# A change to a kernel

A Trainium2 kernel in raw Bass. Each change is traced through the code before it is run; then its result is given, and at the end why.

## The inputs

The reference program's inputs, by name, type and shape:

~~~text
x: float32 [8, 128, 128]
cond_1024: float32 [8, 128]
fside_Bx1x1024x16_0: float32 [8, 1, 128, 16]
L0_cond_router_W: float32 [256, 8]
L0_cond_router_bias: float32 [8]
L0_cond_w1: float32 [128, 256]
L0_cond_w3: float32 [128, 256]
L0_cond_w2: float32 [256, 128]
L0_cond_W1e: float32 [8, 128, 128]
L0_cond_W2e: float32 [8, 128, 128]
L0_ffn_router_w: float32 [8, 128]
L0_ffn_w1: float32 [128, 1536]
L0_ffn_w2: float32 [1536, 128]
L1_cond_W_z: float32 [128, 128]
L1_cond_U_z: float32 [128, 128]
L1_cond_C_z: float32 [128, 128]
L1_cond_b_z: float32 [128]
L1_cond_W_r: float32 [128, 128]
L1_cond_U_r: float32 [128, 128]
L1_cond_C_r: float32 [128, 128]
L1_cond_b_r: float32 [128]
L1_cond_W: float32 [128, 128]
L1_cond_U: float32 [128, 128]
L1_cond_C: float32 [128, 128]
L1_cond_b: float32 [128]
L1_ffn_W1: float32 [8, 128, 512]
L1_ffn_b1: float32 [8, 512]
L1_ffn_W2: float32 [8, 512, 128]
L1_ffn_b2: float32 [8, 128]
L1_ffn_gate_w: float32 [128, 8]
L1_ffn_gate_b: float32 [8]
L1_ffn_temperature: float32 []
L2_cond_W: float32 [128, 128]
L2_cond_fc_bias: float32 [128]
L2_ffn_gate_w: float32 [128, 8]
L2_ffn_gate_b: float32 [8]
L2_ffn_w1: float32 [8, 128, 512]
L2_ffn_b1: float32 [8, 512]
L2_ffn_w2: float32 [8, 512, 128]
L2_ffn_b2: float32 [8, 128]
L3_cond_Wx: float32 [128, 128]
L3_cond_Wh: float32 [128, 128]
L3_cond_b: float32 [128]
L3_ffn_P_w: float32 [64, 128]
L3_ffn_U1: float32 [12, 64]
L3_ffn_U2: float32 [12, 64]
L3_ffn_U3: float32 [12, 64]
L3_ffn_W1: float32 [12, 512, 128]
L3_ffn_W2: float32 [12, 128, 512]
L3_ffn_b2: float32 [12, 128]
~~~

## The kernel

This version passes the check below. Parts that the changes do not touch are left out, as marked.

~~~python
from contextlib import ExitStack
import concourse.bass as bass
from concourse import mybir
F32 = mybir.dt.float32
F32R = mybir.dt.float32r
ALU = mybir.AluOpType
ACT = mybir.ActivationFunctionType
AX = mybir.AxisListType
P = 128
B, T, D = 8, 128, 128
CT = 32
CHUNKS = T // CT
N = CT * B
# ... lines 14 to 17 left out
F = 512
# ... lines 19 to 26 left out
HALF = CT // 2
# ... lines 28 to 39 left out
def layer_units(stream, k, first=0, last=LU):
    return [(stream, i, k) for i in range(first, last)]
UNITS = L0_UNITS[:-HOLD] + layer_units("A", 0) + L0_UNITS[-HOLD:]
UNITS += layer_units("B", 0, 0, LU - HOLD)
for k in range(1, CHUNKS):
    UNITS += layer_units("A", k) + layer_units("B", k - 1, LU - HOLD)
    UNITS += layer_units("B", k, 0, LU - HOLD if k < CHUNKS - 1 else LU)
SLOTS = len(UNITS) + 2
AT = {u: n for n, u in enumerate(UNITS)}
A_START = AT["A", 0, 0]
C3 = AT["A", 0, CHUNKS - 1]
# ... lines 51 to 56 stand in the diff
SETS = {0: 2, 4: 2, 8: 2, 12: 1, 14: 1}
SET_ENDS = [i + 2 * experts - 1 for i, experts in SETS.items()]
SET_EXPERTS = {i + 2 * experts - 1: experts for i, experts in SETS.items()}
RNN_AGAIN = AT["B", LU - 1, CHUNKS - 2] + 4
def unit(n):
    return UNITS[n] if 0 <= n < len(UNITS) else ("", 0, 0)
def fills_y(u):
    return u[0] in "CFcf" and u[:2] != ("C", 0) or u[0] in "AB" and u[1] in SET_ENDS
DOWNS = [n for n, u in enumerate(UNITS) if fills_y(u)]
def filled_by(stream, i, k):
    return DOWNS.index(AT[stream, min(end for end in SET_ENDS if end >= i), k])
def gru_steps(n):
    if n >= A_START:
        return [n - A_START + CT] if n - A_START < (CHUNKS - 1) * CT else []
    return []
GATES = {step * 4 * (A_START - GRU_SLOT) // CT: step for step in range(CT)}
def beat(n, quarter):
    if not GRU_SLOT <= n < A_START:
# ... lines 75 to 80 stand in the diff
    if C3 <= n < C3 + CT // 2:
        return [CT + 2 * (n - C3), CT + 2 * (n - C3) + 1]
    if RNN_AGAIN <= n < len(UNITS):
        return [2 * (CT + n - RNN_AGAIN), 2 * (CT + n - RNN_AGAIN) + 1]
    return []
def rnn_place(step):
    return at((N if step // CT % 2 == 0 else 0) + step % CT * B, B)
RNN_L3 = 2 * (CT + len(UNITS) - RNN_AGAIN)
L3_SCORE, L3_DW = [C3 + i for i in (5, 13)]
W2_SLOTS = [C3 + CT // 2 + i for i in (-4, -3, -2, -1, 6, 7, 8, 9, 10, 11, 12, 13)]
# ... lines 91 to 97 left out
def x_mid(n):
    names = [(name, unit(n - lag)[2]) for name, lag, place in (
        ("c_half", 4, ("c", 2)), ("f_half", 4, ("f", 2)), ("logits_half", 5, ("c", 2)),
# ... lines 101 to 119 left out
def m_of(*name):
    return M_PRO + X.index(name)
# ... lines 122 to 126 left out
def at(start, n):
    return slice(start, start + n)
# ... lines 129 to 134 left out
        self.engine, self.sem, self.n = engine, sem, 0
# ... lines 136 to 139 left out
def adaln_ffn_program(nc, a, out):
    with ExitStack() as ctx:
        def sb(name, shape, dtype=F32, scope=ctx):
            return scope.enter_context(nc.sbuf_tensor(name, shape, dtype))
# ... lines 144 to 150 left out
        sel_pair = sb("sel_pair", [P, N], F32R)
        rank_mask = sb("rank_mask", [P, B])
        earlier = sb("earlier", [P, E3, E3])
# ... lines 154 to 169 left out
        with ExitStack() as first:
            ones_row = sb("ones_row", [1, P], scope=first)
            cond = sb("cond", [B, D], scope=first)
            cond_tok = sb("cond_tok", [D, P], scope=first)
            l3_u_in = sb("l3_u_in", [NR3 * E3, DA], scope=first)
            l3_uT = sb("l3_uT", [DA, NR3 * E3], scope=first)
            l0_rw = sb("l0_rw", [P, 2, E], scope=first)
        product = sb("product", [P, 2 * N])
        h3 = sb("h3", [P, B + T * B])
        xT = h3[:, B:]
        x3 = sb("x3", [P, T * B])
        x_in = x3[:, :].rearrange("p (b d) -> p b d", b=B)
        x1 = sb("x1", [P, T * B])
# ... lines 183 to 193 left out
        pairT = sb("pairT", [P, 3 * B])
        blend = sb("blend", [P, 4 * B])
        cand_keep = sb("cand_keep", [P, 4 * B])
        update, minus_kept = [t[:, :].rearrange("p (b four) -> p four b", four=4)[:, i, :]
                              for t, i in ((blend, 1), (cand_keep, 2))]
# ... lines 199 to 224 left out
        with ExitStack() as early:
# ... lines 226 to 236 left out
            gru_w = sb("gru_w", [P, 3, D], scope=early)
# ... lines 238 to 265 left out
        comb_x = sb("comb_x", [P, T * B // P * E])
# ... lines 267 to 275 left out
        pair_w = sb("pair_w", [P, 4 * D], F32R)
# ... lines 277 to 279 left out
        def mix_places(l, c):
            if (l, c) == (0, 0):
                places = (x3[:, 0:2 * N], 2), (x3[:, 2 * N:], 2), (l3_cmp_a[:, 0:3 * N], 3), (z1m, 1)
            elif (l, c) == (1, CHUNKS - 1):
                places = (x1[:, 0:2 * N], 2), (h_gru[:, 0:2 * N], 2), (z1m_c0[:, :], 2), (x1[:, at(2 * N, N)], 1), (flat(acc_b), 1)
            elif l == 0:
# ... lines 286 to 294 left out
        MIXES = [(0, 0)] + [m for c in range(1, CHUNKS) for m in ((1, c - 1), (0, c))] + [(1, CHUNKS - 1)]
        def mix_loads(l, c, group):
            done = [len(mix_places(*m)) for m in MIXES[:MIXES.index((l, c)) + 1]]
            return len(done) if group < 2 else sum(n - 2 for n in done)
# ... lines 299 to 302 left out
        ZR = psum("ZR")
        HH = psum("HH")
# ... lines 305 to 315 left out
        m_full, m_free = sem("m_full"), sem("m_free")
# ... lines 317 to 320 left out
        gru_zr, gru_gates, gru_rh = sem("gru_zr"), sem("gru_gates"), sem("gru_rh")
        gru_seeds = sem("gru_seeds")
        gru_hh, gru_cand, gru_h, gru_kept = sem("gru_hh"), sem("gru_cand"), sem("gru_h"), sem("gru_kept")
        l1_split, z_scaled, pre_full, l2_gelu = sem("l1_split"), sem("z_scaled"), sem("pre_full"), sem("l2_gelu")
        pair_turned = sem("pair_turned")
# ... lines 326 to 343 left out
        first_loads = [
            (cond[:, :], a["cond_1024"]),
            (rows[:, 0:E], a["L0_cond_router_bias"].unsqueeze(0)),
            (rows[:, E:2 * E], a["L1_ffn_gate_b"].unsqueeze(0)),
            (rows[:, 2 * E:3 * E], a["L2_ffn_gate_b"].unsqueeze(0)),
            (rows[:, 3 * E:], a["L1_ffn_temperature"].unsqueeze(0)),
# ... lines 350 to 352 left out
        small_loads = [
# ... lines 354 to 358 left out
            (pair_bias[:, 0:D], a["L1_cond_b_z"].unsqueeze(0).to_broadcast([40, D])),
            (pair_bias[:, D:2 * D], a["L1_cond_b_r"].unsqueeze(0).to_broadcast([40, D])),
            (pair_bias[:, 2 * D:3 * D], a["L1_cond_b"].unsqueeze(0).to_broadcast([40, D])),
            (pair_bias[:, 3 * D:], a["L2_cond_fc_bias"].unsqueeze(0).to_broadcast([40, D])),
# ... lines 363 to 375 left out
        late_loads = [(gru_w[:, g, :], a["L1_cond_W" + suffix]) for g, suffix in enumerate(("_z", "_r", ""))]
        late_loads += [(gru_u[:, g, :], a["L1_cond_U" + suffix]) for g, suffix in enumerate(("_z", "_r", ""))]
        late_loads += [
            (gate_w[:, 0, :], a["L1_ffn_gate_w"]),
            (gate_w[:, 1, :], a["L2_ffn_gate_w"]),
            (rnn_b[:, :], a["L3_cond_b"].unsqueeze(1)),
# ... lines 382 to 388 left out
        def bank_of(*name):
            return M[m_of(*name) % 2]
        block = ctx.enter_context(nc.Block())
        @block.sync
        def _(sp):
            x_by_step = a["x"].rearrange("b t d -> t b d")
            sp.dma_start(x_in[0:CT, :, :], x_by_step[0:CT, :, :]).then_inc(ld_x[0], 16)
            sp.dma_start(x_in[CT:T, :, :], x_by_step[CT:T, :, :]).then_inc(ld_x[1], 16)
# ... lines 397 to 411 left out
            for half, t in enumerate((l1_dn_first, l1_dn_last)):
# ... lines 413 to 428 left out
            def store_mix(l, c):
                done = MIXES.index((l, c)) + 1
                sp.wait_ge(mix_ready, done)
                for b in range(P // 32):
                    sp.dma_start(dmix[done - 1, :, :, at(b * 32, 32)].rearrange("i e t -> (i e) t"),
                                 mix_turned[at(b * 32, TILES * E), :]).then_inc(mix_stored, 16)
            def load_mix(l, c, pieces=range(E)):
                done = MIXES.index((l, c)) + 1
                sp.wait_ge(mix_stored, 16 * (P // 32) * done)
                e = 0
                for piece, (place, experts) in enumerate(mix_places(l, c)):
                    if piece in pieces:
                        sp.dma_start(place.rearrange("p (i n) -> p i n", i=TILES),
                                     dmix[done - 1, :, at(e, experts), :].rearrange("i e n -> i (e n)").unsqueeze(0)
                                     .to_broadcast([P, TILES, experts * P])).then_inc(mix_loaded[min(piece, 2)], 16)
                    e += experts
            def load_w2(third, first):
                for b in range(W2_LOADS):
                    sp.wait_ge(u_full, first + b)
# ... lines 448 to 450 left out
            for n in range(A_START, C3 + LU):
# ... lines 452 to 454 left out
                for l, stream in enumerate("AB"):
# ... lines 456 to 463 left out
            def load_spread(c):
# ... lines 465 to 470 left out
                sp.dma_start(l3_bc[:, :, :].rearrange("p e n -> p (e n)"),
                             dw1[c, :, :, :].rearrange("i e n -> (i e n)").unsqueeze(0).to_broadcast([P, N * E3])).then_inc(dw_loaded, 16)
# ... lines 473 to 492 left out
        def _(pool):
# ... lines 494 to 504 left out
            own(pool.memset(sel_pair[:, :].bitcast(F32), 0.0))
            pool.memset(pair_w[:, :].bitcast(F32), 0.0).then_inc(zeros, 1)
# ... lines 507 to 511 left out
            pair = sel_pair[:, :].rearrange("p (t b) -> p t b", b=B)
# ... lines 513 to 529 left out
            g = T * B // P - TILES
# ... lines 531 to 533 left out
            own(nc.gpsimd.tensor_tensor(out=least, in0=least, in1=earlier[:, 0:E, 0:E].unsqueeze(1).to_broadcast([P, g, E, E]),
# ... lines 535 to 539 left out
            pool.wait_ge(m_free, m_of("mid", 1) + 1)
            pool.wait_ge(zeros, 3)
            own(nc.gpsimd.tensor_tensor(out=pair_bias[:, 3 * D:], in0=pair_bias[:, 3 * D:], in1=cond_pair[:, :], op=ALU.add))
            own(nc.gpsimd.tensor_copy(pair_w[0:40, :], pair_bias[:, :]))
            nc.gpsimd.tensor_tensor(out=pair_w[32:40, :], in0=pair_bias[32:40, :], in1=pair_w[32:40, :],
# ... lines 545 to 575 left out
        def _(sc):
            sc.dma_start(l0_w13[:, 0, :], a["L0_cond_w1"]).then_inc(ld_w13[0], 16)
            sc.dma_start(l0_w13[:, 1, :], a["L0_cond_w3"]).then_inc(ld_w13[1], 16)
            sc.wait_ge(ident_made, 1)
            nc.scalar.activation(table[:, :], ident[:, 0:1], ACT.Tanh)
            def load_small(loads):
                for dst, src in loads:
                    sc.dma_start(dst, src).then_inc(ld_small, 16)
            sc.wait_ge(zeros, 1)
            load_small(small_loads[:9])
            def sigmoid_c():
                sc.wait_ge(m_free, M_PRO)
                nc.scalar.activation(sig_a[:, 0:T * B // P * E], score[:, 0:T * B // P * E], ACT.Sigmoid).then_inc(l0_sig, 1)
            def mid_copies(n):
                if n == MID_SLOT + 1:
                    m = bank_of("mid", 0)
                    sc.wait_ge(m_full, m_of("mid", 0) + 1)
                    sc.wait_ge(m_free, m_of("mid", 0))
                    nc.scalar.activation(l2_uT[:, :], m[:, 0:P], ACT.Copy)
                    nc.scalar.activation(l2_wT[:, :], m[:, P:2 * P], ACT.Copy).then_inc(m_free, 1)
                if n == MID_SLOT + 2:
                    m = bank_of("mid", 2)
                    sc.wait_ge(m_full, m_of("mid", 2) + 1)
                    sc.wait_ge(m_free, m_of("mid", 1) + 1)
                    nc.scalar.activation(b1T[:, :], m[:, 0:2 * E * Q], ACT.Copy)
                    nc.scalar.activation(b2T[:, :], m[:, at(2 * E * Q, 2 * E)], ACT.Copy)
                    nc.scalar.activation(l3_uT[:, :], m[0:DA, 256:256 + NR3 * E3], ACT.Copy).then_inc(m_free, 1)
                if n == MID_SLOT + 5:
                    sc.wait_ge(m_full, m_of("mid", 3) + 1)
                    sc.wait_ge(m_free, m_of("mid", 3))
                    nc.scalar.activation(pairT[:, :], bank_of("mid", 3)[:, at(64, 3 * B)], ACT.Copy).then_inc(pair_turned, 1)
                    nc.scalar.activation(l3_sT[:, :], bank_of("mid", 3)[:, 0:NR3 * E3], ACT.Copy).then_inc(m_free, 1)
            def gru_gates_of(step):
                sc.wait_ge(gru_zr, 2 * step + 1)
# ... lines 610 to 623 stand in the diff
                                     bias=rnn_b[:, 0:1]).then_inc(rnn_h, 1)
            def hidden(n):
                stream, i, k = unit(n)
                if (stream, i) == ("C", 1) or not stream:
                    return
                sc.wait_ge(u_full, n + 1)
                if (stream, i) in (("C", 0), ("c", 0)):
                    cols = slice(0, N if stream == "c" else 512)
                    nc.scalar.activation(act[:, cols], U[n % 2][:, cols], ACT.Tanh, scale=0.5).then_inc(e_full, 1)
                elif stream in "Cc":
                    nc.scalar.activation(gated[:, n % 4, :], U[n % 2][:, :], ACT.Gelu).then_inc(ga_full, 1)
                elif stream == "f":
                    if (i, k) == (0, 0):
                        sc.wait_ge(ranked_c, 1)
                    nc.scalar.activation(relu[:, (3 * k + i) % 2, :], U[n % 2][:, :], ACT.Relu).then_inc(relu_done, 1)
                elif stream == "F":
                    nc.scalar.activation(relu[:, i % 2, :], U[n % 2][:, :], ACT.Relu).then_inc(relu_done, 1)
                else:
                    for h in range(2):
                        col = (stream == "B") * E * Q + 2 * i + h
                        last = nc.scalar.activation(gated[:, n % 4, h * N:(h + 1) * N], U[n % 2][:, h * N:(h + 1) * N],
                                                    ACT.Gelu, bias=b1T[:, col:col + 1])
                    last.then_inc(ga_full, 1)
            def square_l0(n):
                stream, i, k = unit(n)
                if stream in ("F", "f"):
                    done = k * 6 + i if stream == "F" else 3 * k + i
                    sc.wait_ge(relu_done, done + 1)
                    nc.scalar.activation(gated[:, n % 4, :], relu[:, done % 2, :], ACT.Square).then_inc(ga_full, 1)
            def sigmoid_l0(n):
                if n in SIG_SLOT[:2]:
                    sc.wait_ge(m_free, m_of("logits_half", SIG_SLOT.index(n)) + 1)
                    nc.scalar.activation(sig_a[:, 0:E], score[:, 0:E], ACT.Sigmoid).then_inc(l0_sig, 1)
                elif n in SIG_SLOT:
                    sc.wait_ge(m_free, m_of("logits", SIG_SLOT.index(n) - 1) + 1)
                    nc.scalar.activation(sig_a[:, 0:TILES * E], score[:, 0:TILES * E], ACT.Sigmoid).then_inc(l0_sig, 1)
            def table_of(func):
                nc.scalar.activation(table[:, :], ident[:, 0:1], func)
            def softmax_tanh(count, n, r=R12):
                sc.wait_ge(soft_gap, count)
                nc.scalar.activation(r[1][:, 0:n], r[5][:, 0:n], ACT.Tanh, scale=0.5).then_inc(soft_tanh, 1)
            def routing(n):
                for l, stream in enumerate("AB"):
# ... lines 667 to 670 left out
            def l2_input(n):
                if unit(n - 4)[:2] == ("A", LU - 1):
                    k = unit(n - 4)[2]
                    sc.wait_ge(pre_full, k + 1)
                    nc.scalar.activation(l2_in[:, :], bank_of("zp", k)[:, 0:N], ACT.Gelu).then_inc(l2_gelu, 1)
            def scaled_first_high(j):
                sc.wait_ge(weighted_full, j + 1)
                sc.wait_ge(u_full, AT["B", 2 * j + 1, CHUNKS - 1] + 1)
                nc.scalar.activation(scaled[0][:, 2 * j:2 * j + 2, :].rearrange("p e n -> p (e n)"), l3_weighted[:, j % 2, :],
                                     ACT.Copy).then_inc(scaled_hi, 1)
            def l3_high(n):
                if n - 1 in AHEAD:
                    scaled_first_high(AHEAD.index(n - 1))
                if n in W1_SLOTS:
                    e = W1_SLOTS.index(n)
                    sc.wait_ge(w1_turned, e + 1)
                    nc.scalar.activation(l3_up[0][:, e, :], l3_up_turned[:, e, :], ACT.Copy).then_inc(w1_hi, 1)
                if n - 1 in W2_SLOTS:
                    e = W2_SLOTS.index(n - 1)
                    sc.wait_ge(w2_turned, e + 1)
                    nc.scalar.activation(l3_dn[0][:, e, :, :], l3_dn_turned[:, e, :, :], ACT.Copy).then_inc(w2_hi, 1)
            for n in range(A_START):
                for quarter in range(4):
                    gates, cand_step = beat(n, quarter)
                    if gates is not None:
# ... lines 696 to 701 stand in the diff
                    if quarter == 1 and n - 1 == SIG_LATE:
                        square_l0(n - 1)
                    if quarter == 0 and n == SIG_SLOT[3]:
                        sigmoid_l0(n)
                    if quarter == 0 and n in (GRU_SLOT - 1, GELU_AGAIN):
                        table_of(ACT.Gelu)
                    if quarter == 2 and n == SIG_LATE:
                        table_of(ACT.Sigmoid)
                    if quarter == 0:
                        mid_copies(n)
                    if quarter == 2 and n != SIG_LATE:
                        hidden(n)
                    if quarter == 3 and n == 0:
                        load_small(small_loads[9:])
                    if quarter == 3 and n == 0:
                        sigmoid_c()
                    if quarter == 3 and n not in (SIG_LATE, SIG_SLOT[3]):
# ... lines 719 to 726 stand in the diff
                    gru_gates_of(step)
                    l3_high(n - 1)
                    for early in [r for r in rnn if r < CT]:
                        rnn_step(early)
                    gru_cand_of(step)
                for step in [r for r in rnn[:1] if r >= CT]:
                    rnn_step(step)
                l2_input(n)
                hidden(n)
# ... lines 736 to 747 left out
            def scaled_high(c, j):
                sc.wait_ge(weighted_full, c * (E3 // 2) + j + 1)
                nc.scalar.activation(scaled[0][:, 2 * j:2 * j + 2, :].rearrange("p e n -> p (e n)"), weighted[:, j % 2, :],
                                     ACT.Copy).then_inc(scaled_hi, 1)
            def l3(c, step, route_next):
                for half in range(2):
# ... lines 754 to 757 left out
                    sc.wait_ge(u_full, U0_L3 + c * 2 + half + 1)
                    sc.wait_ge(y_full, Y0_L3 + c * Y_L3)
                    nc.scalar.activation(gated[:, half, :], U[half][:, :], ACT.Gelu).then_inc(l3_hid, 1)
                    sc.wait_ge(l3_hid, 2 * c + half + 1)
                    nc.scalar.activation(hid3[0][:, half, :], gated[:, half, :], ACT.Copy).then_inc(l3_hid_hi, 1)
# ... lines 763 to 770 left out
            def rnn_rest(step):
                if step < T:
# ... lines 773 to 777 left out
            sc.wait_ge(y_free, Y0_L3 + CHUNKS * Y_L3 + 1)
            for b in range(P // CT // 2, P // CT):
                sc.dma_start(out[(TILES - 1) * (P // CT) + b, T - CT:T, :],
                             acc_a[b * CT:(b + 1) * CT, TILES - 1, :]).then_inc(out_last, 16)
        @block.vector
        def _(dve):
# ... lines 784 to 795 left out
            def over(t, g, n):
                return t[:, 0:g].unsqueeze(2).to_broadcast([P, g, n])
            def by_tile(bank):
                return bank[:, 0:TILES * D].rearrange("p (i d) -> p i d", i=TILES)
            def pairs(t, g, n):
                return t[:, 0:g * n * n].rearrange("p (g a b) -> p g a b", g=g, a=n)
            def not_less(scores, g, n, least):
                s = grp(scores, g, n)
                return tt(pairs(least, g, n), s.unsqueeze(2).to_broadcast([P, g, n, n]),
                          s.unsqueeze(3).to_broadcast([P, g, n, n]), ALU.is_ge)
            def rank_compare(scores, g, n, room, parts=range(3)):
# ... lines 807 to 809 left out
                if 1 in parts:
                    own(tt(least, least, earlier[:, 0:n, 0:n].unsqueeze(1).to_broadcast([P, g, n, n]), ALU.mult))
                if 2 in parts:
                    own(tt(both, least, least.rearrange("p g a b -> p g b a"), ALU.subtract))
            def rank_mask_top(g, n, room, r=R12, parts=range(2)):
# ... lines 815 to 818 left out
                if 1 in parts:
                    own(tt(grp(mask, g, n), grp(rank, g, n), limit.unsqueeze(1).to_broadcast([P, g, n]), ALU.is_lt))
# ... lines 821 to 846 left out
            def gru_reset(step):
                h = h_of(step - 1)
                dve.wait_ge(gru_gates, 2 * step + 1)
                if step:
                    dve.wait_ge(gru_h, step)
                stt(rh[:, :], reset[:, :], 1.0, h, ALU.add, ALU.mult).then_inc(gru_rh, 1)
                dve.wait_ge(gru_gates, 2 * step + 2)
                stt(minus_kept, update, 1.0, h, ALU.subtract, ALU.mult).then_inc(gru_kept, 1)
            def gru_update(step):
                dve.wait_ge(gru_cand, step + 1)
# ... lines 857 to 868 stand in the diff
                half = step % CT == CT - 1
                if half:
                    dve.wait_ge(gru_h, step + 1)
                src = h_states[:, at(half * (N // 2), N // 2)]
                cols = at(half * (N // 2), N // 2)
                v.tensor_copy(l1_x[:, cols], src).then_inc(l1_split, 1)
            def x_part(i, steps):
                return v.tensor_copy(xT.rearrange("d (t b) -> d b t", b=B)[:, at(4 * i, 4), steps],
                                     Y[i][:, :].rearrange("d (b t) -> d b t", b=4)[:, :, steps])
            dve.wait_ge(x_turned, 1)
            v.tensor_copy(xT[:, 0:N].rearrange("d (t b) -> d b t", b=B),
                          ZR[:, 0:N].rearrange("d (b t) -> d b t", b=B)).then_inc(x_first, 1)
            for i in range(2):
                dve.wait_ge(x_turned, i + 2)
                x_part(i, at(CT, T - CT)).then_inc(x_rest, 1)
            dve.wait_ge(consts, 4)
            for first, n, chosen in ((0, E, 2), (E, E3, 3)):
                limit = limits[:, at(first, n)]
# ... lines 887 to 890 left out
            v.tensor_copy(cond_tok[:, :].rearrange("d (t b) -> d t b", b=B),
                          condT[:, :].unsqueeze(1).to_broadcast([P, P // B, B])).then_inc(set_up, 1)
            own(v.tensor_copy(bc[:, :], M[0][:, B:B + 3 * E + 1]))
            v.tensor_copy(l0f_rw[:, :], M[0][:, 64:64 + E]).then_inc(m_free, 1)
            own(v.reciprocal(inv_temp[:, :], bc[:, 3 * E:]))
            v.tensor_copy(h3[:, 0:B], condT[:, :]).then_inc(set_up, 1)
            GX = T * B // P
            SX = GX * E
            def scores_c():
                dve.wait_ge(m_full, M_PRO)
                own(v.tensor_copy(okay[:, :], M[1][:, SX:SX + E]))
                tt(grp(score, GX, E), grp(M[1], GX, E), okay[:, :].unsqueeze(1).to_broadcast([P, GX, E]), ALU.add).then_inc(m_free, 1)
            def route_c(tiles, parts):
# ... lines 904 to 907 left out
                if 0 in parts:
                    dve.wait_ge(l0_sig, 1)
                    own(tt(grp(gap, GX, E), grp(sig_a, GX, E), bc[:, 0:E].unsqueeze(1).to_broadcast([P, GX, E]), ALU.add))
# ... lines 911 to 934 left out
            def add_expert(j, pieces, part, acc, comb, first=False):
# ... lines 936 to 940 left out
                if first and part < TILES:
# ... lines 942 to 947 left out
                elif part % TILES == TILES - 1:
                    own(ins)
            def add_half(j, t, experts, part, acc, comb, first=False):
# ... lines 951 to 955 left out
                if first and part == 0:
# ... lines 957 to 975 left out
            def finish(n):
                stream, i, k = unit(n)
                done = gated_by_silu(unit(n))
                if (stream, i) in (("C", 0), ("c", 0)):
                    cols = slice(0, N if stream == "c" else 512)
                    dve.wait_ge(e_full, done)
                    stt(silu[:, cols], act[:, cols], 1.0, U[n % 2][:, cols], ALU.add, ALU.mult).then_inc(silu_done, 1)
                if (stream, i) == ("c", 0):
                    dve.wait_ge(silu_done, done)
                    stt(gated[:, n % 4, 0:N], silu[:, 0:N], 0.5, U[n % 2][:, N:], ALU.mult, ALU.mult).then_inc(gd_full, 1)
                if (stream, i) == ("C", 1):
                    dve.wait_ge(u_full, n + 1)
                    dve.wait_ge(silu_done, done)
                    stt(gated[:, n % 4, :], silu[:, :], 0.5, U[n % 2][:, :], ALU.mult, ALU.mult).then_inc(gd_full, 1)
            def add_l0(n, part):
# ... lines 991 to 1011 left out
                elif stream == "C":
                    experts = [(c, t, k * TILES + t, 2 * (i - 2) + e2) for c, e2, t in PAIR]
                    add_expert(j, experts, part, acc_a, comb_x)
                elif i < 2:
                    add_expert(j, [(c, t, t, 2 * i + e2) for c, e2, t in PAIR], part, acc_b, comb_f[k % 2], i == 0)
                elif part < TILES:
                    add_expert(j, [(t * D, t, t, 2 + i) for t in range(TILES)], part, acc_b, comb_f[k % 2])
            def taken(*name):
                dve.wait_ge(m_full, m_of(*name) + 1)
                return bank_of(*name)
            def later_set_up():
                m = taken("mid", 1)
                dve.wait_ge(m_free, m_of("mid", 0) + 1)
                tt(pair_bias[:, 0:3 * D], pair_bias[:, 0:3 * D], m[0:40, 0:3 * D], ALU.add).then_inc(m_free, 1)
            def take_sums(n):
# ... lines 1027 to 1030 left out
                if (stream, i, k) == ("c", 2, 1):
                    dve.wait_ge(m_free, m_of("mid", 2) + 1)
                if (stream, i, k) == ("f", 2, 0):
                    dve.wait_ge(m_free, m_of("mid", 3) + 1)
                if (stream, i) == ("c", 2):
                    ts(c0[0][:, half], taken("c_half", k)[:, 0:P], 1.0 / 3.0, ALU.mult).then_inc(m_free, 1)
                if (stream, i) == ("f", 2):
                    tt(x1[:, half], xT[:, half], taken("f_half", k)[:, 0:P], ALU.add).then_inc(m_free, 1)
                if (stream, i) == ("C", 5):
                    ts(c0[k % 2][:, :], taken("c", k)[:, 0:N], 1.0 / 3.0, ALU.mult).then_inc(m_free, 1)
                if (stream, i) == ("F", 5):
                    tt(x1[:, at(k * N, N)], xT[:, at(k * N, N)], taken("f", k)[:, 0:N], ALU.add).then_inc(m_free, 1)
                stream, i, k = unit(n - 5)
                if (stream, i) == ("C", 5):
                    v.tensor_copy(score[:, 0:S], taken("logits", k)[:, 0:S]).then_inc(m_free, 1)
                if (stream, i) == ("c", 2):
                    v.tensor_copy(score[:, 0:E], taken("logits_half", k)[:, 0:E]).then_inc(m_free, 1)
# ... lines 1048 to 1069 left out
            def route_f_quarter(n, quarter):
                for i, slot in enumerate(SIG_SLOT):
                    place = 4 * (n - slot - 1) + quarter - 1
# ... lines 1073 to 1084 left out
            def weigh(n):
                stream, i, k = unit(n)
                l, j, first = int(stream == "B"), DOWNS.index(n), i // 2 + 1 - SET_EXPERTS[i]
                if first <= 4:
                    dve.wait_ge(mix_loaded[first // 2], 16 * mix_loads(l, k, first // 2))
                dve.wait_ge(y_full, j + 1)
                for e in range(SET_EXPERTS[i]):
                    by_tile = [t[:, at(e * N, N)].rearrange("p (i t) -> p i t", i=TILES) for t in (product, Y[j % 2])]
                    last = stt(by_tile[0], by_tile[1], b2T[:, at(l * E + first + e, 1)],
                               mix_of(l, k, first + e, 1)[:, 0, :, :], ALU.add, ALU.mult)
                last.then_inc(y_free, 1)
                dve.wait_ge(y_free, j + 1)
            def add_weighed(n, part):
                stream, i, k = unit(n)
                l, x = int(stream == "B"), chunk_of(x1, k)
# ... lines 1100 to 1117 left out
            def routing_scores(l, k):
                bank = taken(f"logits{l}", k)
                tt(grp(score, TILES, E), grp(bank, TILES, E),
                   bc[:, (1 + l) * E:(2 + l) * E].unsqueeze(1).to_broadcast([P, TILES, E]), ALU.add).then_inc(m_free, 1)
                dve.wait_ge(m_free, m_of(f"logits{l}", k) + 1)
# ... lines 1123 to 1125 left out
            def layer_sums(n):
                stream, i, k = unit(n - 3)
                if (stream, i) == ("A", LU - 1):
                    tt(z1m[:, :].rearrange("p (t b) -> p t b", b=B), taken("zp", k)[:, N:].rearrange("p (t b) -> p t b", b=B),
                       rank_mask[:, 0:B].unsqueeze(1).to_broadcast([P, CT, B]), ALU.mult).then_inc(z_scaled, 1)
                stream, i, k = unit(n - 4)
                if (stream, i) == ("A", LU - 1):
                    dve.wait_ge(l2_gelu, k + 1)
                    v.tensor_copy(l2_x[:, :], l2_in[:, :]).then_inc(m_free, 1)
            def turn_weights(weights, turned, on_groups):
                own(v.transpose(turned[:, :, :].rearrange("p i t -> p (i t)"), weights.rearrange("p i t -> p (i t)")))
                return tt(on_groups[:, :].rearrange("p (i b t) -> p i b t", i=TILES, t=32),
                          turned[:, :, :].unsqueeze(2).to_broadcast([P, TILES, P // 32, 32]),
                          group_mask[:, :].unsqueeze(1).unsqueeze(3).to_broadcast([P, TILES, P // 32, 32]), ALU.mult)
            def turn_mix(l, k):
                done = MIXES.index((l, k))
                dve.wait_ge(comb_ready, routed(l, k))
                if done:
                    dve.wait_ge(mix_stored, 16 * (P // 32) * done)
                v.transpose(mix_turned[:, :], mix[:, :]).then_inc(mix_ready, 1)
            def routing(n):
                for l, stream in enumerate("AB"):
# ... lines 1148 to 1174 left out
            def l3_scores(idx, bank):
                dve.wait_ge(m_full, idx + 1)
                v.tensor_copy(R3[0][:, :], bank[:, 0:GR * E3]).then_inc(m_free, 1)
                dve.wait_ge(m_free, idx + 1)
# ... lines 1179 to 1186 left out
            def taken_late(n):
                if n == L3_SCORE:
                    l3_scores(m_of("score", 0), bank_of("score", 0))
# ... lines 1190 to 1193 left out
            def twice(x):
                return x.rearrange("p (i t) -> p i t", i=TILES).unsqueeze(1).to_broadcast([P, 2, TILES, P])
# ... lines 1196 to 1227 left out
            for n in range(A_START):
                for quarter in range(4):
                    gates, cand_step = beat(n, quarter)
# ... lines 1231 to 1235 left out
                    if quarter == 0:
# ... lines 1237 to 1242 left out
                    route_f_quarter(n, quarter)
                    if quarter == 2:
                        take_sums(n)
                    if n != 3:
                        add_l0(n - 3, quarter)
                    if quarter == 3 and REST_C + 2 <= n < REST_C + 6:
                        route_c(range(TILES, GX), (n - REST_C,))
            for n in range(A_START, SLOTS):
                steps = gru_steps(n)
# ... lines 1252 to 1278 left out
            def l3_scale(c, j):
                done = c * (E3 // 2) + j
                if j == 0:
                    dve.wait_ge(dw_loaded, 16 * (c + 1))
                dve.wait_ge(scaled_all, done - 1 - E3 // 2 + len(POOL_FIRST))
# ... lines 1284 to 1287 left out
            def l3(c, route_next):
# ... lines 1289 to 1304 left out
                v.tensor_copy(acc_a[:, :, :], by_tile(M[0])).then_inc(m_free, 1)
                dve.wait_ge(m_free, sums + 1)
# ... lines 1307 to 1309 left out
                for j, (i, e0, count) in enumerate(down_groups(c)):
# ... lines 1311 to 1328 left out
        def _(pe):
# ... lines 1330 to 1334 left out
            def use_columns(columns):
                nonlocal width
                width = columns
            def tmm(out, lhsT, rhs, start=True, stop=True, shared=False):
                cols = lhsT.shape[-1]
                if width == whole:
                    return mm(out, lhsT, rhs, start, stop, shared)
                for col in range(0, cols, width):
                    part = at(col, min(width, cols - col))
                    last = mm(out[part, :], lhsT[:, part], rhs, start, stop, shared)
                return last
# ... lines 1346 to 1349 left out
            def mm3(out, lhsT, rhs, first, last, shared=False):
                mm(out, lhsT[0], rhs[0], first, False, shared)
# ... lines 1352 to 1355 left out
            def wait_m(idx):
                pe.wait_ge(m_free, idx - 1)
            def transpose_tiles(bank, acc):
                for i in range(TILES):
                    last = turn(bank[:, i * P:(i + 1) * P], acc[:, i, :])
                last.then_inc(m_full, 1)
            def keep_busy(products):
                for _ in range(products):
                    mm(HH[:, 0:P], ident[:, :], ident[:, :])
# ... lines 1365 to 1367 left out
            for b in range(B):
                last = nc.tensor.transpose(ZR[:, at(b * CT, CT)], x_in[0:CT, b, :], ident[0:CT, 0:CT])
            last.then_inc(x_turned, 1)
            keep_busy(4)
            def turn_rest():
                pe.wait_ge(ld_x[1], 16)
                for i in range(2):
                    for b in range(4):
                        last = nc.tensor.transpose(Y[i][:, b * T:(b + 1) * T], x_in[:, 4 * i + b, :], ident[:, :])
                    last.then_inc(x_turned, 1)
            def router_c():
# ... lines 1379 to 1384 left out
                rows_again = [l0_rw[:, half, :].unsqueeze(1).to_broadcast([P, P // E, E]) for half in range(2)]
                for i in range(T * B // P):
                    tmm(M[1][:, at(i * E, P)], xT[:, i * P:(i + 1) * P], rows_again[0])
                pe.wait_ge(set_up, 1)
                last = tmm(M[1][:, at(T * B // P * E, P)], cond_tok[:, :], rows_again[1])
                last.then_inc(m_full, 1)
            def bank(*name):
                wait_m(m_of(*name))
                return bank_of(*name)
            def later_set_up():
                pe.wait_ge(ld_small, 16 * SMALL)
                m = bank("mid", 0)
                turn(m[:, 0:P], l2_v[:, :])
                turn(m[:, P:2 * P], l2_w_in[:, :]).then_inc(m_full, 1)
                m = bank("mid", 1)
                pe.wait_ge(set_up, 2)
                tmm(m[0:40, 0:3 * D], cond_tok[:, 0:40], gru_c[:, :]).then_inc(m_full, 1)
            def address_set_up():
                m = bank("mid", 2)
                tmm(m[:, 0:2 * E * Q + 2 * E], b1_in[:, :], ident[0:2 * E * Q + 2 * E, 0:2 * E * Q + 2 * E])
                tmm(m[0:DA, 256:256 + NR3 * E3], l3_u_in[:, :], ident[0:NR3 * E3, 0:NR3 * E3]).then_inc(m_full, 1)
            def score_set_up():
                pe.wait_ge(m_free, m_of("mid", 2) + 1)
                m = bank("mid", 3)
                tmm(m[:, 0:NR3 * E3], l3_p_in[:, :], l3_uT[:, :])
                pe.wait_ge(pair_ready, 1)
# ... lines 1411 to 1421 stand in the diff
                    pe.wait_ge(gru_gates, 2 * T)
                if c == 2:
                    pe.wait_ge(rnn_h, 2 * CT)
                if c == 3:
                    pe.wait_ge(rnn_h, 3 * CT)
                pe.wait_ge(summed[1], c + 1)
                product(ZR[:, at(N if c % 2 == 0 else 0, N)], rnn_w[:, 0, :], x3[:, at(c * N, N)], c % 2 == 1, False, True)
            def rnn_step(step, product):
                if step:
# ... lines 1431 to 1452 stand in the diff
                        rnn_early(step - (T - CT))
                    tmm((ZR, HH)[g][:, at(step % CT * B, B)], gru_u[:, g, :], h, False, False, True).then_inc(gru_zr, 1)
            def gru_cand_of(step):
                pe.wait_ge(gru_rh, step + 1)
                tmm(HH[:, at(N + step % CT * B, B)], gru_u[:, 2, :], rh[:, :], False, False, True).then_inc(gru_hh, 1)
            def wait_hidden(n):
                stream, i, k = unit(n)
                if (stream, i) == ("C", 0):
                    pe.wait_ge(silu_done, gated_by_silu(unit(n)))
                elif (stream, i) in (("C", 1), ("c", 0)):
                    pe.wait_ge(gd_full, gated_by_silu(unit(n)))
                else:
                    pe.wait_ge(ga_full, made_by_act(n))
            def project(n, halves=(0, 1)):
                stream, i, k = unit(n)
                if not stream:
                    return
                if 0 in halves:
                    project_waits(n)
                for h in halves:
                    u = U[n % 2][:, h * N:(h + 1) * N]
                    if stream in "AB":
                        cols = at((2 * i + h) % Q * P, P)
                        last = tmm(u, up[stream == "B"][:, i // 2, cols], (l1_x, l2_x)[stream == "B"][:, :])
                    elif stream == "F":
                        last = tmm(u, l0f_up[:, at((2 * i + h) * P, P)], c0[k % 2][:, :])
                    elif stream in "cf":
                        for j in (2 * h, 2 * h + 1):
                            if stream == "f":
                                w = l0f_up[:, at((4 * i + j) * P, P)]
                            else:
                                w = l0_up[:, 4 * (i - 1) + j, :] if i else l0_w13[:, h, at(j % 2 * P, P)]
                            last = tmm(U[n % 2][:, at(j * P, P)], w, (xT if stream == "c" else c0[0])[:, at(k * P, P)])
                    else:
                        w = l0_w13[:, i, h * P:(h + 1) * P] if i < 2 else l0_up[:, 2 * (i - 2) + h, :]
                        last = tmm(u, w, xT[:, k * N:(k + 1) * N])
                if 1 in halves:
                    last.then_inc(u_full, 1)
            def project_waits(n):
# ... lines 1492 to 1500 left out
                if (stream, i) == ("f", 0):
                    pe.wait_ge(m_free, m_of("c_half", k) + 1)
                if (stream, i) == ("F", 0):
                    pe.wait_ge(m_free, m_of("c", k) + 1)
                if (stream, i) == ("A", 0):
                    pe.wait_ge(l1_split, 2 * (k + 1))
                if (stream, i) == ("B", 0):
                    pe.wait_ge(m_free, m_of("zp", k) + 1)
# ... lines 1509 to 1532 left out
            def down(n, halves=(0, 1)):
# ... lines 1534 to 1550 left out
                if stream in "cf":
                    for part in halves:
                        for q in (2 * part, 2 * part + 1):
# ... lines 1554 to 1557 left out
                            elif stream == "c":
                                last = tmm(y[:, at(q * D, D)], hid, l0_dn[:, 4 * (i - 1) + q, :])
                            elif i == 0:
# ... lines 1561 to 1566 left out
                for t in halves:
                    for h in range(2):
# ... lines 1569 to 1571 left out
                        elif stream == "C":
                            last = tmm(y[:, (2 * t + h) * D:(2 * t + h + 1) * D], hid, l0_dn[:, 2 * (i - 2) + h, :])
                        elif i < 2:
# ... lines 1575 to 1579 left out
            def logits(n):
# ... lines 1581 to 1583 left out
                if stream == "A":
                    pe.wait_ge(gru_h, (k + 1) * CT)
                    m, x = bank("logits0", k), h_states
                else:
                    pe.wait_ge(m_free, m_of("zp", k) + 1)
                    m, x = bank("logits1", k), l2_in
                for t, xt in enumerate(tiles(x)):
                    last = tmm(m[:, t * E:(t + 1) * E], xt, gate_w[:, int(stream == "B"), :])
                last.then_inc(m_full, 1)
            def sums_l0(n):
                stream, i, k = unit(n - 4)
                if (stream, i) == ("C", 5):
                    pe.wait_ge(y_free, DOWNS.index(n - 4) + 1)
                    transpose_tiles(bank("c", k), acc_a)
                if (stream, i) == ("F", 5):
                    pe.wait_ge(y_free, DOWNS.index(n - 4) + 1)
                    transpose_tiles(bank("f", k), acc_b)
                if (stream, i) in (("c", 2), ("f", 2)):
                    pe.wait_ge(y_free, DOWNS.index(n - 4) + 1)
                    turn(bank(stream + "_half", k)[:, 0:P], (acc_a if stream == "c" else acc_b)[:, k, :]).then_inc(m_full, 1)
                stream, i, k = unit(n - 5)
                if (stream, i) == ("c", 2):
                    pe.wait_ge(m_free, m_of("c_half", k) + 1)
                    tmm(bank("logits_half", k)[:, 0:E], c0[0][:, at(k * P, P)], l0f_rw[:, :]).then_inc(m_full, 1)
                if (stream, i) == ("C", 5):
                    pe.wait_ge(m_free, m_of("c", k) + 1)
                    m = bank("logits", k)
                    for t, x in enumerate(tiles(c0[k % 2])):
# ... lines 1612 to 1618 left out
            def l2_inner(n):
                if unit(n - 3)[:2] == ("A", LU - 1):
                    k = unit(n - 3)[2]
                    m, x = bank("zp", k), x1[:, at(k * N, N)]
                    tmm(m[:, 0:N], pair_w[:, 3 * D:].bitcast(F32), sel_pair[:, :].bitcast(F32), True, False, True)
# ... lines 1624 to 1628 left out
            def l3_scores(c, idx, bank, product):
                pe.wait_ge(l3_ready, 2 * c + 1)
                wait_m(idx)
                for i in range(TILES):
                    last = product(bank[:, i * NR3 * E3:(i + 1) * NR3 * E3], l3_in[:, i * P:(i + 1) * P], l3_sT[:, :])
                last.then_inc(m_full, 1)
            def l3_first(n):
                if n == L3_SCORE:
                    l3_scores(0, m_of("score", 0), bank_of("score", 0), tmm)
            for n in range(A_START):
                if n == GRU_SLOT:
                    use_columns(tiled)
                for quarter in range(4):
                    gates, cand_step = beat(n, quarter)
# ... lines 1643 to 1646 left out
                    if quarter < 2:
                        project(n, (quarter,))
                    else:
                        if quarter == 2:
                            sums_l0(n)
                        down(n - 2, (quarter - 2,))
                if n == 0:
                    turn_rest()
                    router_c()
                if n == MID_SLOT:
                    later_set_up()
                if n == MID_SLOT + 1:
                    address_set_up()
                if n == MID_SLOT + 4:
# ... lines 1661 to 1685 stand in the diff
                l2_inner(n)
                l3_first(n)
            def l3(c, step, route_next):
                m0, y0 = M0_L3 + c * M_L3, Y0_L3 + c * Y_L3
                for n, (e, q) in enumerate(L3_UPS, 1):
                    if e % 2 == q == 0:
                        if c:
                            pe.wait_ge(scaled_all, (c - 1) * (E3 // 2) + len(POOL_FIRST) + e // 2 + 1)
                        else:
                            pe.wait_ge(*low_of(e // 2))
# ... lines 1696 to 1713 left out
                for j, (i, e0, count) in enumerate(down_groups(c)):
# ... lines 1715 to 1733 left out
            def rnn_rest(step):
                if step < T:
                    if step == T - CT:
                        rnn_inputs(CHUNKS - 1, mm)
# ... lines 1738 to 1749 left out
def kernel(**inputs):
# ... lines 1751 to 1759 left out
    out = nc.dram_tensor("out_dram", (B, T, D), F32, kind="ExternalOutput").ap()
# ... lines 1761 to 1763 left out
~~~

## The check

Each version is built for the chip and then run in the instruction-level simulator with its race detector on. The run must end, and the outputs must be finite and agree with the reference within bounds. A version can fail by a data race, a semaphore race, a deadlock, NaN or inf, wrong values, a read of memory that it has not written, or a refusal by the build. The simulator fills memory that was never written with NaN and refuses most reads of bytes that still belong to an earlier tile.

## Change 1, to the kernel above

~~~diff
--- before.py
+++ after.py
@@ -51,6 +51,7 @@
 SIG_SLOT = [AT["c", 2, t] + 5 for t in range(2)] + [AT["C", 5, k] + 5 for k in range(1, CHUNKS)]
 SIG_SLOT[3] = AT["C", 5, CHUNKS - 1] + 1
 SIG_LATE = SIG_SLOT[2]
+GELU_LAST = SIG_SLOT[4] + 1
 GELU_AGAIN = AT["F", 5, 1]
 W1_LOAD_SLOTS = [AT["A", 0, k] + after for k in (1, 2) for after in (-4, -1, 8, 11, 14, 17)]
 W1_SLOTS = [AT[stream, i, k] for k in (1, 2) for stream, i in zip("AAABBB", (7, 10, 13, 6, 7, 10))]
@@ -75,6 +76,9 @@
         return None, None
     g = 4 * (n - GRU_SLOT) + quarter
     return GATES.get(g), GATES.get(g - 2)
+PIECES = T // HALF
+SEEDED = {HALF * (p - 1) + 1: p for p in range(2, PIECES)}
+INPUTS = {HALF * (p - 1) + (9 if p == 1 else 5) + i: (p, g) for p in range(1, PIECES) for i, g in enumerate((1, 0, 2))}
 def rnn_steps(n):
     if C3 - CT <= n < C3:
         return [n - (C3 - CT)]
@@ -610,14 +614,20 @@
                 nc.scalar.activation(reset[:, :], HH[:, at(step % CT * B, B)], ACT.Tanh, scale=0.5).then_inc(gru_gates, 1)
                 sc.wait_ge(gru_zr, 2 * step + 2)
                 nc.scalar.activation(update, ZR[:, at(step % CT * B, B)], ACT.Tanh, scale=0.5).then_inc(gru_gates, 1)
-                if step % CT == CT - 1 and step < T - 1:
+                if step in SEEDED:
                     sc.wait_ge(pair_turned, 1)
-                    sc.wait_ge(gru_gates, 2 * step + 2)
-                    nc.scalar.activation(ZR[:, 0:N].rearrange("p (t b) -> p t b", b=B),
-                                         pairT[:, 0:B].unsqueeze(1).to_broadcast([P, CT, B]), ACT.Copy).then_inc(gru_seeds, 1)
+                    sc.wait_ge(gru_gates, 2 * step)
+                    nc.scalar.activation(ZR[:, at(SEEDED[step] % 2 * P, P)].rearrange("p (t b) -> p t b", b=B),
+                                         pairT[:, 0:B].unsqueeze(1).to_broadcast([P, HALF, B]), ACT.Copy).then_inc(gru_seeds, 1)
             def gru_cand_of(step):
                 sc.wait_ge(gru_hh, step + 1)
                 nc.scalar.activation(cand_twice, HH[:, at(N + step % CT * B, B)].unsqueeze(2).to_broadcast([P, B, 2]), ACT.Tanh).then_inc(gru_cand, 1)
+                for g in range(2):
+                    if step - g in SEEDED:
+                        sc.wait_ge(gru_cand, step + 1)
+                        nc.scalar.activation(HH[:, at(g * N + SEEDED[step - g] % 2 * P, P)].rearrange("p (t b) -> p t b", b=B),
+                                             pairT[:, at((1 + g) * B, B)].unsqueeze(1).to_broadcast([P, HALF, B]),
+                                             ACT.Copy).then_inc(gru_seeds, 1)
             def rnn_step(step):
                 sc.wait_ge(rnn_pre, step + 1)
                 nc.scalar.activation(h3[:, at((step + 1) * B, B)], ZR[:, rnn_place(step)], ACT.Tanh,
@@ -696,6 +706,8 @@
                         gru_gates_of(gates)
                     if cand_step is not None:
                         gru_cand_of(cand_step)
+                    if quarter == 2 and n == GELU_LAST:
+                        table_of(ACT.Gelu)
                     if quarter == 0 and n - 1 == SIG_LATE:
                         sigmoid_l0(n - 1)
                         hidden(n - 1)
@@ -719,8 +731,6 @@
                         sigmoid_l0(n)
                     if quarter == 3 and n != SIG_LATE:
                         square_l0(n)
-                    if quarter == 3 and n == A_START - 1:
-                        table_of(ACT.Gelu)
             for n in range(A_START, SLOTS):
                 steps, rnn = gru_steps(n), rnn_steps(n)
                 for step in steps:
@@ -857,12 +867,6 @@
                 dve.wait_ge(gru_kept, step + 1)
                 v.tensor_tensor_scan(out=h_gru[:, at(step % CT * 4 * B, 4 * B)], data0=blend[:, :], data1=cand_keep[:, :],
                                      initial=0.0, op0=ALU.mult, op1=ALU.add).then_inc(gru_h, 1)
-                if step % CT == CT - 1 and step < T - 1:
-                    dve.wait_ge(pair_turned, 1)
-                    for g in range(2):
-                        last = v.tensor_copy(HH[:, at(g * N, N)].rearrange("p (t b) -> p t b", b=B),
-                                             pairT[:, at((1 + g) * B, B)].unsqueeze(1).to_broadcast([P, CT, B]))
-                    last.then_inc(gru_seeds, 1)
             def split_l1(step):
                 if step % CT not in (CT // 2 + 4, CT - 1):
                     return
@@ -1411,11 +1415,16 @@
                 for g in range(3):
                     last = tmm(m[:, at(64 + g * B, B)], pair_w[:, g * D:(g + 1) * D].bitcast(F32), sel_pair[:, 0:B].bitcast(F32))
                 last.then_inc(m_full, 1)
-            def gru_inputs(chunk, first, columns, start):
-                for g, bank in ((0, ZR[:, at(first, columns)]), (1, HH[:, at(first, columns)]), (2, HH[:, at(N + first, columns)])):
-                    if chunk == 0:
-                        tmm(bank, pair_w[:, g * D:(g + 1) * D].bitcast(F32), sel_pair[:, 0:columns].bitcast(F32), start and g != 2, False, True)
-                    tmm(bank, gru_w[:, g, :], x1[:, at(chunk * N + first, columns)], False, False, True)
+            def gru_inputs(piece, g):
+                first = piece % 2 * P
+                bank = (ZR[:, at(first, P)], HH[:, at(first, P)], HH[:, at(N + first, P)])[g]
+                if piece < 2:
+                    pe.wait_ge(m_free, m_of("f_half", piece) + 1)
+                    tmm(bank, pair_w[:, g * D:(g + 1) * D].bitcast(F32), sel_pair[:, 0:P].bitcast(F32), piece == 0 and g != 2, False, True)
+                else:
+                    pe.wait_ge(m_free, m_of("f", piece // 2) + 1)
+                    pe.wait_ge(gru_seeds, 3 * (piece - 1))
+                tmm(bank, gru_w[:, g, :], x1[:, at(piece * P, P)], False, False, True)
             def rnn_inputs(c, product):
                 if c == 1:
                     pe.wait_ge(rnn_h, CT)
@@ -1431,22 +1440,24 @@
                     pe.wait_ge(rnn_h, step)
                 product(ZR[:, rnn_place(step)], rnn_w[:, 1, :], h3[:, at(step * B, B)], False, False, True).then_inc(rnn_pre, 1)
             def rnn_early(step):
-                if step == 0:
-                    rnn_inputs(0, tmm)
                 rnn_step(step, tmm)
             def gru_gates_of(step):
                 if step == 0:
                     pe.wait_ge(gru_scaled, 1)
                     pe.wait_ge(pair_ready, 1)
+                    for g in (1, 0, 2):
+                        gru_inputs(0, g)
                 else:
+                    if step in INPUTS:
+                        pe.wait_ge(gru_cand, step)
+                        gru_inputs(*INPUTS[step])
+                    if step == T - CT - 1:
+                        pe.wait_ge(gru_cand, step)
+                        rnn_inputs(0, tmm)
                     pe.wait_ge(gru_h, step)
-                if step < CT and step % HALF == 0:
-                    pe.wait_ge(m_free, m_of("f_half", step // HALF) + 1)
-                    gru_inputs(0, step * B, P, step == 0)
-                elif step % CT == 0:
-                    pe.wait_ge(m_free, m_of("f", step // CT) + 1)
-                    pe.wait_ge(gru_seeds, 2 * (step // CT))
-                    gru_inputs(step // CT, 0, N, False)
+                    for done in (1, 2):
+                        if step - done in SEEDED:
+                            pe.wait_ge(gru_seeds, 3 * SEEDED[step - done] - 5 + done)
                 h = h_states[:, at((step - 1) % CT * B, B)]
                 for g in (1, 0):
                     if g == 0 and step >= T - CT:
@@ -1661,25 +1672,25 @@
                     score_set_up()
             for n in range(A_START, SLOTS):
                 rnn = rnn_steps(n)
-                seeded = [step for step in gru_steps(n) if step % CT == 0]
-                if seeded:
-                    project(n)
+                first = [step for step in gru_steps(n) if step % CT == 0]
                 for step in gru_steps(n):
                     gru_gates_of(step)
                 logits(n)
-                if seeded:
+                if first:
                     down(n - 2)
                 else:
                     project(n)
                 for step in gru_steps(n):
                     gru_cand_of(step)
+                if first:
+                    project(n)
                 for step in [step for step in rnn[:1] if step >= CT]:
                     if step % CT == 0:
                         rnn_inputs(step // CT, tmm)
                     rnn_step(step, tmm)
                 sums_l0(n)
                 l2_pre(n)
-                if not seeded:
+                if not first:
                     down(n - 2)
                 for step in rnn[1:]:
                     rnn_step(step, tmm)
~~~

### Trace

1. Hunks in order.
 - Constants: GELU_LAST added.
 - Tables: PIECES, SEEDED and INPUTS added.
 - ACT: seeds ZR by half chunk, and HH in `gru_cand_of`; both count on `gru_seeds`.
 - ACT: `table_of(ACT.Gelu)` moves from A_START-1 to GELU_LAST.
 - DVE: the HH seeding and its `pair_turned` wait are removed.
 - PE: `gru_inputs(piece, g)` covers 128 columns of one gate.
 - PE: input calls in `gru_gates_of` are respread, and `rnn_inputs(0)` moves from step 96 to step 95.
 - PE slot loop: in slots with step % 32 == 0, `project(n)` goes after the candidate product.

2. Tables by hand. HALF = 16 and PIECES = 8. SEEDED = {17:2, 33:3, 49:4, 65:5, 81:6, 97:7}. INPUTS holds 9,10,11 for piece 1 (gates 1,0,2), 21,22,23 for piece 2, up to 101,102,103 for piece 7. Piece p uses columns p%2*128, which are those of steps 16p to 16p+15, since step 16 sits at 16*8 = 128.

3. Is a half still in use when it is seeded? Piece 2 overwrites columns 0:128, last read for step 15. The ZR seed waits `gru_gates` 34, so the gates of steps 0 to 16 are done. The HH seeds follow `gru_cand` 18 and 19, past candidate 15. Piece 7 at step 97 overwrites piece 5 (steps 80 to 95), with `gru_gates` at 194. The halves are free in both cases.

4. Seed counts. For p=2, ACT posts 1 (ZR, gates 17), 2 (HH r, after candidate 17) and 3 (HH candidate, after candidate 18). PE at step 18 waits 3*2-5+1 = 2, and at step 19 waits 3. For p=7 the counts are 16, 17, 18, and the waits at steps 98 and 99 are 17 and 18. `gru_inputs` waits 3*(piece-1): 3 for piece 2, 18 for piece 7. Only ACT increments now, on a strictly FIFO queue, so each value has one meaning.

5. Can ACT's seed writes meet PE in one bank? The Trainium skill's PSUM page says any two different engines on one bank and quadrant at once raise a collision, even at different columns. The ZR seed of step 17 follows `gru_zr` 36, the last ZR product of that step. PE's next product is the candidate, in HH; its next ZR product is in gates 18, behind `gru_seeds` 2. HH seed r follows `gru_hh` 18 and precedes the same wait. HH seed 3 follows candidate 18, with PE's next HH product behind `gru_seeds` 3. At step 97 the early RNN product precedes the z product, and the next early RNN product is behind 17. No overlap remains.

6. Can PE's new input products meet ACT reads? At step 22, `pe.wait_ge(gru_cand, step)` means candidate 21 finished, and with it the earlier ACT read of ZR. The next ACT reads wait for `gru_zr` of step 22. At step 102, ACT's `rnn_step(5)` reads ZR before candidate 101 in ACT's order, so `gru_cand` 102 covers it. Step 9 has the same shape: candidate 8 is done and reset 9 has not begun.

7. Written bits. At step 0 the order is g = 1, 0, 2. HH gets start at g=1, ZR at g=0; g=2 is without start and lands on cleared bits, so it overwrites. Piece 1 is without start on columns 128:256, also clear: the pair product overwrites and the x1 product adds. Later pieces add onto seeds at columns whose bits are set. Does anything clear them midway? `rnn_inputs(0)` passes c % 2 == 1, false. `rnn_inputs(1)` clears ZR, but waits `gru_gates` 2*T. Each bias is therefore counted once.

8. Is x1 ready, and can the earlier waits hang? Pieces 0 and 1 wait for `f_half`, pieces 2 to 7 for `f` of piece//2 = 1,1,2,2,3,3, matching columns piece*128 in chunks of 256. F3 ends with the HOLD units after A0, and piece 6 is first wanted at step 85, slot A_START+53, well beyond. Chunk 2 is wanted at step 53, slot A_START+21, after its L0 units. For step 9 (f_half 1) and step 21 (f 1) the unit order and GRU_SLOT are in left-out lines. GELU_AGAIN = AT["F",5,1] must precede the Gelu units of a later C chunk, which puts F1 before at least one C chunk and well ahead of A_START. Step 21 falls two thirds through the stretch. This is likely sufficient, not proven.

9. `rnn_inputs(0)` at step 95, slot A_START+63. The wait list is `gru_cand` 95 and `summed[1]` 1. With 16 units per layer stream, B0 ends at A_START+47+HOLD. RNN_AGAIN uses four slots after a B end for the same kind of sum, giving A_START+51+HOLD, below 63 for a small HOLD. ZR columns 256:512 have no earlier live contents. ACT's last ZR read before it is update 94, completed before candidate 94.

10. `pairT`: ACT writes it in `mid_copies` and posts `pair_turned`. The ZR seed of step 17 waits for that, and the HH seeds follow on ACT. Could ACT block at step 17 before making it? PE at step 0 needs `m_free` for f_half 0. DVE posts that only after `m_free` of mid 3, which ACT's later copy in the same block posts. So it exists before step 0. The removed DVE block took only its own `pair_turned` wait with it; no other DVE line printed reads pairT.

11. Moved `project(n)`. Slot A_START: gates 32, logits, `down(n - 2)`, candidate 32, project. `down` needs hidden(n-2) from earlier ACT work. ACT runs gates, candidate, then `hidden(n)`, which waits `u_full`; nothing ACT must do earlier in the slot needs project(n). DVE's `finish` waits on `u_full` only in C units, absent here. Slots A_START+32 and +64 run the same way. No cycle appears in the printed lines.

12. Legality: the seeds are fp32 ACT writes to PSUM, [128,16,8], from a broadcast SBUF operand. Input products are 128 columns within one bank. The Gelu preload writes only `table`, and its placement changes no values.

13. Weighing. The riskiest new access is ACT's HH seeding next to PE's recurrent products; `pe.wait_ge(gru_seeds, 3 * SEEDED[step - done] - 5 + done)` closes it. What remains is the unseen slot constants behind the earlier `m_free` waits. The forecast is that the version passes.

Verdict before the run: it passes the check (chance of passing: 86 in 100).

### Result

The version passed the check. It also gave the right result on a Trainium2 chip.

## Why change 1 passed

A near version failed with a data race:

~~~text
PsumBankConflict: PSUM bank conflict (core 0): Activation READ(HH) and the earlier PE WRITE(HH) both use PSUM bank 7, partitions 0-31, and nothing orders them: the earlier instruction is PE instruction #177 and engine Activation is only synchronized with PE instructions through #168.
Prior Instruction I-5275 :  PE Matmult out=[dt.float32@HH_set+256:[[512, 32], [1, 128]]] in=[dt.float32@x1_set:[[1024, 128], [1, 128]], dt.float32@gru_w_set+256:[[384, 128], [1, 32]]] start_tensor_calc=False stop_tensor_calc=False tile_size=(128, 32) tile_position=(0, 0) 
[cut]
~~~

From that version to this one (the hunks that bear on the fault; 2 others are left out):

~~~diff
--- before.py
+++ after.py
@@ -1445,8 +1446,17 @@
                     pe.wait_ge(gru_scaled, 1)
                     pe.wait_ge(pair_ready, 1)
-                    gru_inputs(0, 1)
-                    gru_inputs(0, 0)
+                    for g in (1, 0, 2):
+                        gru_inputs(0, g)
                 else:
+                    if step in INPUTS:
+                        pe.wait_ge(gru_cand, step)
+                        gru_inputs(*INPUTS[step])
+                    if step == T - CT - 1:
+                        pe.wait_ge(gru_cand, step)
+                        rnn_inputs(0, tmm)
                     pe.wait_ge(gru_h, step)
+                    for done in (1, 2):
+                        if step - done in SEEDED:
+                            pe.wait_ge(gru_seeds, 3 * SEEDED[step - done] - 5 + done)
                 h = h_states[:, at((step - 1) % CT * B, B)]
                 for g in (1, 0):
@@ -1454,13 +1464,7 @@
                         rnn_early(step - (T - CT))
                     tmm((ZR, HH)[g][:, at(step % CT * B, B)], gru_u[:, g, :], h, False, False, True).then_inc(gru_zr, 1)
-                if step == 0:
-                    gru_inputs(0, 2)
             def gru_cand_of(step):
                 pe.wait_ge(gru_rh, step + 1)
                 tmm(HH[:, at(N + step % CT * B, B)], gru_u[:, 2, :], rh[:, :], False, False, True).then_inc(gru_hh, 1)
-                if step in INPUTS:
-                    gru_inputs(*INPUTS[step])
-                if step == T - CT - 2:
-                    rnn_inputs(0, tmm)
             def wait_hidden(n):
                 stream, i, k = unit(n)
~~~

The easiest place to break is an input product that PE issues into HH or ZR behind a product whose semaphore already releases ACT to read that bank. The PSUM page of the Trainium skill has the deciding rule: two engines may not use one bank and quadrant at once, even at different columns.

The near version broke it. Its message shows a PE matmul writing `HH_set+256` from `x1_set` and `gru_w_set+256`. That is gate 2 of piece 0, the call `gru_inputs(0, 2)` placed after the loop whose products carry `.then_inc(gru_zr, 1)`. The message names the other side only as an ACT read of HH, and that instruction's own line is cut; it is likely the `reset` read, released by `gru_zr` 1. ACT is synchronized with PE only through #168, and the write is #177.

Here `for g in (1, 0, 2):` issues all three gates before the first product that raises `gru_zr`. The skill states that matmuls complete in program order, so the wait for `gru_zr` covers them.

The near version's later pieces had the same shape: `gru_inputs(*INPUTS[step])` followed the product that raises `gru_hh`, and those that write HH ran beside the `cand_twice` read. They now stand behind `pe.wait_ge(gru_cand, step)` and ahead of the next `gru_zr`, as does `rnn_inputs(0, tmm)`. The race of those pieces alone was not run.

The trace in hindsight. The forecast was right. Step 6 decided it: `gru_cand` puts the earlier ACT reads before the input products, and the next `gru_zr` puts the products before the next reads. Step 7 gives the order g = 1, 0, 2 at step 0 only for the written bits; no step says that gate 2 must precede the `gru_zr` products, which is the near version's fault. Step 13 ranks the HH seeding as riskiest instead.

Steps 8 and 9 rested on left-out lines for GRU_SLOT, the L0 unit order and HOLD, and step 8 guessed F1's place from GELU_AGAIN. The pass settles that the `f_half`, `f` and `summed[1]` waits are met without a hang, and that the moved `project(n)` closes no cycle.

To carry over. When matmuls are moved within a PE stream that shares a PSUM bank with an ACT reader, check both sides of each one: a wait for the last read of that bank before it, and the semaphore that releases the next read raised only after it, even where the columns differ.
